# A change to a kernel

A Trainium2 kernel in Tile for eight cores. Each change is traced through the code before it is run; then its result is given, and at the end why.

## The inputs

From the reference program:

~~~python
kernel_name = 'mk_conv_preact_d2_conv_nchw256_0dce19'
~~~

The reference program's inputs, by name, type and shape, before any split over the cores:

~~~text
x: bfloat16 [16, 256, 64, 64]
L0_conv_W_qkv: bfloat16 [384, 256]
L0_conv_W_out: bfloat16 [256, 128]
L0_conv_b_out: bfloat16 [256]
L0_conv_g_norm: bfloat16 [256]
L0_conv_g_out: bfloat16 [256]
L1_conv_w_qkv: bfloat16 [768, 256]
L1_conv_w_dw: bfloat16 [768, 1, 5, 5]
L1_conv_w_pw: bfloat16 [96, 8, 8]
L1_conv_w_proj: bfloat16 [256, 512]
L1_conv_bn_gamma: bfloat16 [256]
L1_conv_bn_beta: bfloat16 [256]
L1_conv_bn_mean: bfloat16 [256]
L1_conv_bn_var: bfloat16 [256]
~~~

## The kernel

This version passes the check below.

~~~python
import contextlib
import ml_dtypes
import numpy as np
import concourse.bass as bass
import concourse.tile as tile
from concourse import mybir
from concourse.libnrt import ArmIdentity
from concourse.kernels.custom_comms.operand import get_peer_info
DT = mybir.dt
BF = DT.bfloat16
F32 = DT.float32
AF = mybir.ActivationFunctionType
ALU = mybir.AluOpType
AX = mybir.AxisListType
POOL = mybir.EngineType.Pool
CORES = ("core_a", "core_b", "hbm")
GROUPS = [list(range(8))]
NIMG = 2
OUT_CHUNKS = 4
OUT_PX = 4096 // OUT_CHUNKS
STAGE = 546
FIRST_STORES = 8
FIRST_SENDS = 4
def input_shard_spec():
    return {
        "x": (CORES, None, None, None),
        "L1_conv_w_dw": (CORES, None, None, None),
        "L1_conv_w_pw": (CORES, None, None),
    }
def _tap_selection():
    s = np.zeros((100, 2, 24, 32), np.float32)
    for half in range(2):
        for q in range(24):
            r, yo, xo = q // 8, (q % 8) // 4, q % 4
            for ys in range(2):
                for xs in range(4):
                    ky, kx = 2 * r + ys - yo, 4 * half + xs - xo
                    if 0 <= ky < 5 and 0 <= kx < 5:
                        for c in range(4):
                            s[c * 25 + ky * 5 + kx, half, q, c * 8 + ys * 4 + xs] = 1.0
    return s
def _block_mask(n):
    i = np.arange(128) // n
    return (i[:, None] == i[None, :]).astype(np.float32)
class Kernel:
    def __init__(self, tc, ins, outs):
        self.tc, self.nc, self.ins, self.out = tc, tc.nc, ins, outs[0]
        self.flip = 0
    def act(self, out, in_, func=AF.Copy, **kw):
        return self.nc.scalar.activation(out, in_, func, **kw)
    def evict_biased(self, out, in_, bias):
        self.flip ^= 1
        if self.flip:
            self.act(out, in_, AF.Identity, bias=bias)
        else:
            self.nc.vector.tensor_scalar(out, in_, bias, None, ALU.add)
    def transpose(self, out, in_):
        k = in_.shape[0]
        self.nc.tensor.transpose(out, in_, self.ident[0:k, 0:k])
    def column(self, pool, name, n):
        nc = self.nc
        t = pool.tile([128, n], BF, name=f"{name}_b")
        nc.sync.dma_start(out=t[:], in_=self.ins[name][:].rearrange("(b p) -> p b", p=128))
        f = self.const.tile([128, n], F32, name=f"{name}_f")
        nc.vector.tensor_copy(f[:], t[:])
        return f
    def table(self, name, array, dtype=BF, pool=None, queue=None):
        nc = self.nc
        array = array.astype(ml_dtypes.bfloat16 if dtype == BF else np.float32)
        t = (pool or self.const).tile(list(array.shape), dtype, name=name)
        (queue or nc.scalar).dma_start(out=t[:], in_=nc.inline_tensor(array, name=name + "_src")[:, :])
        return t
    def constants(self):
        nc, const = self.nc, self.const
        self.ident = self.table("ident", np.eye(128))
        self.mean8 = self.table("mean8", _block_mask(8) / 8.0, F32)
        self.ones = const.tile([128, 128], BF, name="ones")
        nc.vector.memset(self.ones[:], 1.0)
        self.eps = const.tile([128, 3], F32, name="eps")
        for i, e in enumerate((1e-5, 1e-12, 1e-15)):
            nc.vector.memset(self.eps[:, i : i + 1], e)
    def late_constants(self):
        self.mask32 = self.table("mask32", _block_mask(32) * 32.0**-0.5, F32, queue=self.nc.sync)
        self.mask8 = self.table("mask8", _block_mask(8), F32, queue=self.nc.sync)
        xs = np.arange(128) % 4
        self.edge = self.table("edge", np.stack([xs >= 2, xs < 2], 1), F32, queue=self.nc.sync)
        head = np.arange(128) // 8
        pick = head[:, None] == np.arange(32)[None, :]
        self.pick = self.table("pick", pick, F32, queue=self.nc.sync)
        self.spread = self.table("spread", np.tile(pick.T, (4, 1)), queue=self.nc.sync)
    def rsqrt(self, out, in_, eps_col, tmp):
        self.act(tmp, in_, AF.Ln, bias=self.eps[:, eps_col : eps_col + 1])
        self.act(out, tmp, AF.Exp, scale=-0.5)
    def conv_weights(self, setup):
        nc, tc, ins = self.nc, self.tc, self.ins
        dw = setup.tile([12, 200], BF, name="dw")
        nc.scalar.dma_start(out=dw[:], in_=ins["L1_conv_w_dw"][:, :, :, :].rearrange("(g c) u a b -> g (c u a b)", g=12))
        pw = setup.tile([96, 8], BF, name="pw")
        nc.scalar.dma_start(out=pw[:], in_=ins["L1_conv_w_pw"][:, :, :].rearrange("g o c -> (g o) c"))
        rep = self.table("rep", np.tile(np.repeat(np.eye(8), 8, 1), (1, 2)), pool=setup)
        sel = self.table("sel", _tap_selection().reshape(100, 1536), pool=setup)
        sel = sel[:].rearrange("k (a b c) -> k a b c", a=2, b=24)
        dwT = setup.tile([100, 2, 12], BF, name="dwT")
        for hf in range(2):
            pt = self.ps_a.tile([128, 1024], BF, name="psa")
            self.transpose(pt[0:100, 0:12], dw[:, 100 * hf : 100 * hf + 100])
            nc.vector.tensor_copy(dwT[:, hf, :], pt[0:100, 0:12])
        pwT = setup.tile([8, 96], BF, name="pwT")
        pt = self.ps_a.tile([128, 1024], BF, name="psa")
        self.transpose(pt[0:8, 0:96], pw[:])
        nc.vector.tensor_copy(pwT[:], pt[0:8, 0:96])
        pr = self.ps_b.tile([128, 512], F32, name="psb")
        nc.tensor.matmul(pr[:, 0:96], rep[:], pwT[:], start=True, stop=True)
        pwr = setup.tile([128, 12, 8], BF, name="pwr")
        nc.vector.tensor_copy(pwr[:], pr[:, 0:96].rearrange("p (g o) -> p g o", g=12))
        ps = self.ps_a.tile([128, 512], F32, name="psa")
        taps = dwT[:].rearrange("k f (h t) -> k f t h", t=3)
        for q in range(24):
            for half in range(2):
                for hf in range(2):
                    row = 64 * half + 32 * hf
                    nc.tensor.matmul(
                        ps[row : row + 32, 12 * q : 12 * q + 12],
                        sel[:, half, q, :],
                        taps[:, hf],
                        start=True,
                        stop=True,
                        tile_position=(0, row),
                    )
        band = setup.tile([128, 3, 4, 24], BF, name="band")
        for t in range(3):
            nc.vector.tensor_copy(band[:, t], ps[:, 0:288].rearrange("p (q t h) -> p t h q", t=3, h=4)[:, t])
        wl = setup.tile([128, 3, 4, 192], BF, name="wl")
        pwv = pwr[:].rearrange("p (h t) o -> p t h o", t=3)
        for t in range(3):
            for h in range(4):
                if t:
                    o = wl[:, t, h].rearrange("p (q o) -> p q o", o=8)
                    i0 = band[:, t, h].unsqueeze(2).to_broadcast([128, 24, 8])
                    i1 = pwv[:, t, h].unsqueeze(1).to_broadcast([128, 24, 8])
                else:
                    o = wl[:, t, h].rearrange("p (r o x) -> p r o x", r=3, o=8)
                    i0 = band[:, t, h].rearrange("p (r x) -> p r x", r=3).unsqueeze(2).to_broadcast([128, 3, 8, 8])
                    i1 = pwv[:, t, h].unsqueeze(1).unsqueeze(3).to_broadcast([128, 3, 8, 8])
                nc.vector.tensor_tensor(o, i0, i1, ALU.mult)
        wp = setup.tile([128, 6, 2, 192], BF, name="wpair")
        for half in range(2):
            for e in range(2):
                nc.sync.dma_start(
                    out=wp[64 * e : 64 * e + 64, :, half, :],
                    in_=wl[64 * half : 64 * half + 64].rearrange("p t (g e) f -> p (t g) e f", e=2)[:, :, e],
                )
        self.wd = self.dram.tile([128, 8, 2304], BF, name="wd")
        gather = contextlib.ExitStack()
        cc = gather.enter_context(tc.collective(replica_groups=GROUPS, shared_outs=[self.wd[:]], sems=1))
        inc = cc.remote_dma_broadcast_einops(
            self.wd[:], wp[:].rearrange("p a b f -> p (a b f)"), remote_sem=cc.sems[0], repeat="R p f -> S p R f"
        )
        def finish():
            cc.wait_inc(cc.sems[0], inc, acquire=[self.wd[:]])
            gather.close()
        return finish
    def weights0(self, setup):
        nc, ins, const, V = self.nc, self.ins, self.const, self.nc.vector
        self.w0 = const.tile([128, 2, 384], BF, name="w0")
        nat = setup.tile([128, 3, 256], BF, name="nat0")
        nc.sync.dma_start(out=nat[:], in_=ins["L0_conv_W_qkv"][:, :].rearrange("(b p) c -> p b c", p=128))
        g_norm = self.column(setup, "L0_conv_g_norm", 2)
        gn16 = const.tile([128, 2], F32, name="gn16")
        V.tensor_scalar(gn16[:], g_norm[:], 16.0, None, ALU.mult)
        for cb in range(2):
            pt = self.ps_a.tile([128, 1024], BF, name="psa")
            for b in range(3):
                self.transpose(pt[:, 128 * b : 128 * b + 128], nat[:, b, 128 * cb : 128 * cb + 128])
            V.tensor_scalar(self.w0[:, cb, :], pt[:, 0:384], gn16[:, cb : cb + 1], None, ALU.mult)
        g_out = self.column(setup, "L0_conv_g_out", 2)
        b_out = self.column(setup, "L0_conv_b_out", 2)
        self.g16 = const.tile([128, 2], F32, name="g16")
        V.tensor_scalar(self.g16[:], g_out[:], 16.0, None, ALU.mult)
        self.b_out = b_out
        self.bg = const.tile([128, 2], F32, name="bg")
        V.tensor_tensor(self.bg[:], b_out[:], self.g16[:], ALU.mult)
        self.wo = const.tile([128, 256], BF, name="wo")
        nat = setup.tile([128, 2, 128], BF, name="nat1")
        nc.sync.dma_start(out=nat[:], in_=ins["L0_conv_W_out"][:, :].rearrange("(b p) c -> p b c", p=128))
        pt = self.ps_a.tile([128, 1024], BF, name="psa")
        for b in range(2):
            self.transpose(pt[:, 128 * b : 128 * b + 128], nat[:, b, :])
        V.tensor_copy(self.wo[:], pt[:, 0:256])
    def weights1(self, setup):
        nc, ins, const, V = self.nc, self.ins, self.const, self.nc.vector
        gamma = self.column(setup, "L1_conv_bn_gamma", 2)
        beta = self.column(setup, "L1_conv_bn_beta", 2)
        mean = self.column(setup, "L1_conv_bn_mean", 2)
        var = self.column(setup, "L1_conv_bn_var", 2)
        tmp = const.tile([128, 2], F32, name="bntmp")
        inv = const.tile([128, 2], F32, name="bninv")
        self.rsqrt(inv[:], var[:], 0, tmp[:])
        V.tensor_tensor(inv[:], inv[:], gamma[:], ALU.mult)
        self.bnb = const.tile([128, 2], F32, name="bnb")
        V.tensor_tensor(tmp[:], mean[:], inv[:], ALU.mult)
        V.tensor_tensor(self.bnb[:], beta[:], tmp[:], ALU.subtract)
        self.w1 = const.tile([128, 2, 3, 2, 128], BF, name="w1")
        nat = setup.tile([128, 6, 256], BF, name="nat2")
        nc.sync.dma_start(out=nat[:], in_=ins["L1_conv_w_qkv"][:, :].rearrange("(b p) c -> p b c", p=128))
        for cb in range(2):
            pt = self.ps_a.tile([128, 1024], BF, name="psa")
            for b in range(6):
                self.transpose(pt[:, 128 * b : 128 * b + 128], nat[:, b, 128 * cb : 128 * cb + 128])
            src = pt[:, 0:768].rearrange("p (u h t d) -> p t u h d", u=2, t=3, d=8)
            for t in range(3):
                V.tensor_copy(self.w1[:, cb, t, :, :].rearrange("p u (h d) -> p u h d", d=8), src[:, t])
        self.wp = const.tile([128, 4, 256], BF, name="wp")
        nat = setup.tile([128, 2, 512], BF, name="nat3")
        nc.sync.dma_start(out=nat[:], in_=ins["L1_conv_w_proj"][:, :].rearrange("(b p) c -> p b c", p=128))
        for ob in range(2):
            V.tensor_scalar(nat[:, ob, :], nat[:, ob, :], inv[:, ob : ob + 1], None, ALU.mult)
        pt = self.ps_a.tile([128, 1024], BF, name="psa")
        for blk in range(4):
            for ob in range(2):
                o = 256 * blk + 128 * ob
                self.transpose(pt[:, o : o + 128], nat[:, ob, 128 * blk : 128 * blk + 128])
        V.tensor_copy(self.wp[:].rearrange("p a b -> p (a b)"), pt[:])
    def follow(self, one, behind):
        order = mybir.DependencyInfo(mybir.DependencyClass.NoSync, mybir.DependencyReason.DATA)
        self.tc.add_manual_dep(one.ins, behind.ins.name, order, reason="order on one queue")
    def group_norm(self, src, ring, spare=None, behind=None):
        nc, V = self.nc, self.nc.vector
        st = self.small.tile([128, 2, 8, 6], F32, name="bnst" + ring)
        mv = self.small.tile([128, 2, 2], F32, name="bnmv" + ring)
        sq = self.small.tile([128, 2], F32, name="gnsq" + ring)
        for cb in range(2):
            first = 4 if cb and spare is not None else 0
            for c in range(first, 8):
                one = V.bn_stats(st[:, cb, c, :], src[:, cb, 512 * c : 512 * c + 512])
                if behind is not None:
                    self.follow(one, behind)
            V.bn_aggr(mv[:, cb, :], st[:, cb, first:, :])
        V.tensor_tensor(sq[:], mv[:, :, 0], mv[:, :, 0], ALU.mult)
        V.tensor_tensor(mv[:, :, 1], mv[:, :, 1], sq[:], ALU.add)
        if spare is not None:
            sums = self.small.tile([128, 2], F32, name="gnsums")
            xh = src[:, 1, 0:2048]
            self.act(spare[:, 0:2048], xh, AF.Copy, scale=1.0 / 2048, accum_out=sums[:, 0:1])
            self.act(spare[:, 2048:4096], xh, AF.Square, scale=2048.0**-0.5, accum_out=sums[:, 1:2])
            V.tensor_tensor(sums[:], sums[:], mv[:, 1, :], ALU.add)
            V.tensor_scalar(mv[:, 1, :], sums[:], 0.5, None, ALU.mult)
        ps = (self.ps_b if ring == "psb" else self.ps_a).tile([128, 512], F32, name=ring)
        nc.tensor.matmul(ps[:, 0:4], self.mean8[:], mv[:].rearrange("p a b -> p (a b)"), start=True, stop=True)
        g = self.small.tile([128, 2, 2], F32, name="gng" + ring)
        V.tensor_copy(g[:].rearrange("p a b -> p (a b)"), ps[:, 0:4])
        V.tensor_tensor(sq[:], g[:, :, 0], g[:, :, 0], ALU.mult)
        V.tensor_tensor(sq[:], g[:, :, 1], sq[:], ALU.subtract)
        V.tensor_scalar(sq[:], sq[:], 0.0, None, ALU.max)
        rstd = self.small.tile([128, 2], F32, name="gnrstd" + ring)
        nb = self.small.tile([128, 2], F32, name="gnnb" + ring)
        tmp = self.small.tile([128, 2], F32, name="gntmp" + ring)
        self.rsqrt(rstd[:], sq[:], 0, tmp[:])
        V.tensor_tensor(nb[:], g[:, :, 0], rstd[:], ALU.mult)
        V.tensor_scalar(nb[:], nb[:], -1.0, None, ALU.mult)
        return rstd, nb
    def load(self, img, X):
        nc = self.nc
        xin = self.ins["x"][img].rearrange("(cb p) h w -> p cb (h w)", p=128)
        for cb in range(2):
            for k in range(2):
                nc.sync.dma_start(out=X[:, cb, 2048 * k : 2048 * k + 2048], in_=xin[:, cb, 2048 * k : 2048 * k + 2048])
    def sum_squares(self, ps, t0, sq):
        for k in range(4):
            for cb in range(2):
                self.nc.tensor.matmul(
                    ps[:, t0 + k : t0 + k + 1],
                    sq[:, cb, 128 * k : 128 * k + 128],
                    self.ones[:, 0:1],
                    start=cb == 0,
                    stop=cb == 1,
                )
    def wide(self, ring, dtype=F32):
        pool = {"psa": self.ps_a, "psb": self.ps_b, "psq": self.ps_q}[ring]
        return pool.tile([128, 512 if dtype == F32 else 1024], dtype, name=ring)
    def layer0_norm(self, img, X):
        self.qT = self.l0.tile([128, 4096], BF, name="qT")
        rstd, nb = self.group_norm(X, "psb", self.qT[:] if img == 0 else None, self.kmaxed if img else None)
        for k in range(4):
            for cb in range(2):
                xc = X[:, cb, 1024 * k : 1024 * k + 1024]
                self.nc.vector.tensor_scalar(xc, xc, rstd[:, cb : cb + 1], nb[:, cb : cb + 1], ALU.mult, ALU.add)
    def layer0(self, img, X):
        nc, V, T = self.nc, self.nc.vector, self.nc.tensor
        xin = self.ins["x"][img].rearrange("(cb p) h w -> p cb (h w)", p=128)
        qT = self.qT
        r_kv, r_q, r_t = ("psb", "psq", "psb") if img else ("psa", "psb", "psq")
        if img == 0:
            V.tensor_copy(self.next_x[:].rearrange("p c (k x) -> p c k x", k=2)[:, :, :, 0], X[:, :, 4094:4096])
        ssq = self.ps_q.tile([128, 512], F32, name="psq")
        lnq = self.small.tile([128, 32], F32, name="lnq")
        iv = self.small.tile([128, 32], F32, name="ivq", bufs=2)
        for c in range(8):
            xc = X[:, :, 512 * c : 512 * c + 512]
            sq = self.l0.tile([128, 2, 512], BF, name="sq", bufs=2)
            self.act(sq[:, 0], xc[:, 0], AF.Square)
            (nc.gpsimd if img else V).tensor_tensor(sq[:, 1], xc[:, 1], xc[:, 1], ALU.mult)
            self.sum_squares(ssq, 4 * c, sq)
            if c % 4 == 3:
                h = slice(16 * (c // 4), 16 * (c // 4) + 16)
                self.rsqrt(iv[:, h], ssq[:, h], 1, lnq[:, h])
        KV = self.l0.tile([128, 32, 258], BF, name="KV")
        V.memset(KV[:, :, 256:258], 1.0)
        K = KV[:, :, 0:128]
        mt = self.l0.tile([128, 8, 128], BF, name="kmax")
        for t4 in range(8):
            psq = self.wide(r_q)
            for pr in range(2):
                ps = self.wide(r_kv)
                for k in range(2):
                    t = 4 * t4 + 2 * pr + k
                    xt = X[:, :, 128 * t : 128 * t + 128]
                    kq = 2 * pr + k
                    for cb in range(2):
                        T.matmul(psq[:, 128 * kq : 128 * kq + 128], xt[:, cb], self.w0[:, cb, 0:128], start=cb == 0, stop=cb == 1)
                        T.matmul(ps[:, 256 * k : 256 * k + 256], xt[:, cb], self.w0[:, cb, 128:384], start=cb == 0, stop=cb == 1)
                    self.act(KV[:, t, 0:256], ps[:, 256 * k : 256 * k + 256], scale=iv[:, t : t + 1])
            qv = psq[:].rearrange("p (a d) -> p a d", d=32)
            mx = self.small.tile([128, 16], F32, name="qmx", bufs=2)
            V.tensor_reduce(mx[:], qv, AX.X, ALU.max)
            qs = self.l0.tile([128, 512], F32, name="qs", bufs=2)[:].rearrange("p (a b) -> p a b", b=32)
            V.tensor_tensor(qs, qv, mx[:].unsqueeze(2).to_broadcast([128, 16, 32]), ALU.subtract)
            eq = self.l0.tile([128, 512], BF, name="eq", bufs=2)[:].rearrange("p (a b) -> p a b", b=32)
            for k in range(4):
                t = 4 * t4 + k
                self.act(
                    eq[:, 4 * k : 4 * k + 4].rearrange("p a b -> p (a b)"),
                    qs[:, 4 * k : 4 * k + 4].rearrange("p a b -> p (a b)"),
                    AF.Exp,
                    scale=iv[:, t : t + 1],
                )
            sm = self.small.tile([128, 16], F32, name="qsum", bufs=2)
            V.tensor_reduce(sm[:], eq, AX.X, ALU.add)
            rs = self.small.tile([128, 16], F32, name="qrec", bufs=2)
            V.reciprocal(rs[:], sm[:])
            normalise = V if img == 0 and t4 < 3 else nc.gpsimd
            normalise.tensor_tensor(eq, eq, rs[:].unsqueeze(2).to_broadcast([128, 16, 32]), ALU.mult)
            pt = self.wide(r_t, BF)
            for k in range(4):
                self.transpose(pt[:, 128 * k : 128 * k + 128], eq[:, 4 * k : 4 * k + 4, :].rearrange("p a b -> p (a b)"))
            V.tensor_copy(qT[:, 512 * t4 : 512 * t4 + 512], pt[:, 0:512])
            if t4 == 3:
                V.tensor_tensor(mt[:], K[:, 0:8], K[:, 8:16], ALU.max)
            elif t4 > 3 and t4 % 2:
                V.tensor_tensor(mt[:], mt[:], K[:, 4 * t4 - 4 : 4 * t4 + 4], ALU.max)
        w = 4
        while w >= 1:
            V.tensor_tensor(mt[:, 0:w], mt[:, 0:w], mt[:, w : 2 * w], ALU.max)
            w //= 2
        pt = self.ps_b.tile([128, 1024], BF, name="psb")
        self.transpose(pt[:, 0:128], mt[:, 0, :])
        km = self.small.tile([128, 1], F32, name="km")
        self.kmaxed = V.tensor_reduce(km[:], pt[:, 0:128], AX.X, ALU.max)
        dg = self.small.tile([128, 128], BF, name="kdiag")
        V.tensor_scalar(dg[:], self.ident[:], km[:, 0:1], None, ALU.mult)
        ps = self.ps_b.tile([128, 512], F32, name="psb")
        T.matmul(ps[:, 0:128], self.ones[:], dg[:], start=True, stop=True)
        mb = self.small.tile([128, 128], BF, name="kmb")
        V.tensor_copy(mb[:], ps[:, 0:128])
        ctx = self.ps_q.tile([128, 512], F32, name="psq")
        for part in range(4):
            Kp = K[:, 8 * part : 8 * part + 8]
            V.tensor_tensor(Kp, Kp, mb[:].unsqueeze(1).to_broadcast([128, 8, 128]), ALU.subtract)
            self.act(Kp, Kp, AF.Exp)
            for t in range(8 * part, 8 * part + 8):
                T.matmul(ctx[:, 0:129], KV[:, t, 0:128], KV[:, t, 128:257], start=t == 0, stop=t == 31)
        rd = self.small.tile([128, 1], F32, name="krec")
        V.reciprocal(rd[:], ctx[:, 128:129])
        cn = self.small.tile([128, 128], BF, name="ctxn")
        V.scalar_tensor_tensor(cn[:], ctx[:, 0:128], rd[:, 0:1], self.mask32[:], ALU.mult, ALU.mult)
        pt = self.ps_b.tile([128, 1024], BF, name="psb")
        self.transpose(pt[:, 0:128], cn[:])
        ct = self.small.tile([128, 128], BF, name="ctxT")
        V.tensor_copy(ct[:], pt[:, 0:128])
        ps = self.ps_b.tile([128, 512], F32, name="psb")
        T.matmul(ps[:, 0:256], ct[:], self.wo[:], start=True, stop=True)
        Mt = self.small.tile([128, 256], BF, name="Mt")
        V.tensor_copy(Mt[:], ps[:, 0:256])
        for c in range(8):
            sl = slice(512 * c, 512 * c + 512)
            xr = self.l0.tile([128, 2, 512], BF, name="xr", bufs=2)
            nc.sync.dma_start(out=xr[:], in_=xin[:, :, sl])
            og = self.l0.tile([128, 2, 512], BF, name="og", bufs=2)
            s2 = self.l0.tile([128, 2, 512], BF, name="sq", bufs=2)
            for ob in range(2):
                ps = self.wide(r_kv)
                T.matmul(ps[:], Mt[:, 128 * ob : 128 * ob + 128], qT[:, sl], start=True, stop=True)
                self.act(s2[:, ob, :], ps[:], AF.Square, bias=self.b_out[:, ob : ob + 1])
                if ob and img == 0:
                    self.act(og[:, ob, :], ps[:], AF.Identity, scale=self.g16[:, ob : ob + 1], bias=self.bg[:, ob : ob + 1])
                else:
                    V.tensor_scalar(og[:, ob, :], ps[:], self.g16[:, ob : ob + 1], self.bg[:, ob : ob + 1], ALU.mult, ALU.add)
            ssq = self.ps_q.tile([128, 512], F32, name="psq")
            self.sum_squares(ssq, 0, s2)
            ln = self.small.tile([128, 4], F32, name="lno", bufs=2)
            iv = self.small.tile([128, 4], BF, name="ivo", bufs=2)
            self.rsqrt(iv[:], ssq[:, 0:4], 1, ln[:])
            ps = self.ps_b.tile([128, 512], F32, name="psb")
            for k in range(4):
                T.matmul(
                    ps[:, 128 * k : 128 * k + 128],
                    iv[:, k : k + 1].to_broadcast([128, 128]),
                    self.ident[:],
                    start=True,
                    stop=True,
                )
            ivb = self.l0.tile([128, 512], BF, name="eq", bufs=2)
            self.act(ivb[:], ps[:])
            for ob in range(2):
                (nc.gpsimd if ob and img == 0 else V).tensor_tensor(og[:, ob, :], og[:, ob, :], ivb[:], ALU.mult)
                (V, nc.gpsimd)[ob].tensor_tensor(X[:, ob, sl], og[:, ob, :], xr[:, ob, :], ALU.add)
    def layer0_second(self):
        self.layer0_norm(1, self.next_x)
        self.layer0(1, self.next_x)
    def kv_weights(self, blk, Tk, Tv):
        nc, V, T = self.nc, self.nc.vector, self.nc.tensor
        acc = self.ps_a.tile([128, 512], F32, name="psa")
        for i in range(32):
            T.matmul(acc[:, 0:129], Tk[:, i, :], Tv[:, i, 0:129], start=i == 0, stop=i == 31)
        kv = self.small.tile([128, 128], BF, name="kvB")
        V.tensor_tensor(kv[:], acc[:, 0:128], self.mask8[:], ALU.mult)
        ks = self.small.tile([128, 1], F32, name="ksum")
        V.tensor_copy(ks[:], acc[:, 128:129])
        D = self.small.tile([128, 32], BF, name=f"D{blk}")
        V.tensor_scalar(D[:], self.pick[:], ks[:, 0:1], None, ALU.mult)
        pt = self.ps_a.tile([128, 1024], BF, name="psa")
        self.transpose(pt[:, 0:128], kv[:])
        kt = self.small.tile([128, 128], BF, name="kvT")
        V.tensor_copy(kt[:], pt[:, 0:128])
        ps = self.ps_a.tile([128, 512], F32, name="psa")
        T.matmul(ps[:, 0:256], kt[:], self.wp[:, blk, :], start=True, stop=True)
        Fw = self.small.tile([128, 256], BF, name=f"F{blk}")
        V.tensor_copy(Fw[:], ps[:, 0:256])
        self.D[blk], self.F[blk] = D, Fw
    def bank(self):
        if self.img:
            return self.ps_b.tile([128, 512], F32, name="psb")
        return self.ps_a.tile([128, 512], F32, name="psa")
    def reciprocals(self, blk, half):
        T = self.nc.tensor
        q = self.Q[blk]
        ps = self.bank()
        for j in range(4):
            px = 2048 * half + 512 * j
            T.matmul(
                ps[32 * j : 32 * j + 32, :], self.D[blk][:], q[:, px : px + 512], start=True, stop=True, tile_position=(0, 32 * j)
            )
        self.act(ps[:], ps[:], AF.Ln, bias=self.eps[:, 2:3])
        r = self.l1.tile([128, 512], BF, name="r1", bufs=2)
        self.act(r[:], ps[:], AF.Exp, scale=-1.0)
        return blk, half, r
    def scale_q(self, blk, half, r):
        V, T = self.nc.vector, self.nc.tensor
        q = self.Q[blk]
        for j in range(4):
            px = 2048 * half + 512 * j
            pr = self.bank()
            T.matmul(
                pr[:], self.spread[32 * j : 32 * j + 32, :], r[32 * j : 32 * j + 32, :], start=True, stop=True, tile_position=(32 * j, 0)
            )
            V.tensor_tensor(q[:, px : px + 512], q[:, px : px + 512], pr[:], ALU.mult)
    def project(self, X, t, u):
        nc, T = self.nc, self.nc.tensor
        st = self.st[self.st_turn]
        self.st_turn ^= 1
        xv = X[:].rearrange("p cb (i y j x) -> p cb y x i j", i=32, y=2, j=16, x=4)
        for y in range(2):
            for x in range(4):
                ps = self.ps_a.tile([128, 512], F32, name="psa")
                for cb in range(2):
                    T.matmul(ps[:], self.w1n[:, cb, t, u, :], xv[:, cb, y, x], start=cb == 0, stop=cb == 1)
                ph, base = self.phase(y, x)
                self.evict_biased(st[:, ph, base : base + 512], ps[:], self.qkvb[:, 2 * t + u : 2 * t + u + 1])
        return st
    def phase(self, y, x):
        return 4 * y + (x + 2) % 4, 17 if x >= 2 else 16
    def pixel_major(self, st, dst, relu):
        for y in range(2):
            for xp in range(2):
                pt = self.ps_a.tile([128, 1024], BF, name="psa")
                for k in range(8):
                    ph, base = self.phase(y, 2 * xp + k // 4)
                    lo = base + 128 * (k % 4)
                    self.transpose(pt[:, 128 * k : 128 * k + 128], st[:, ph, lo : lo + 128])
                n = 8 * (2 * y + xp)
                src = pt[:].rearrange("p (a b) -> p a b", a=8)
                if relu:
                    self.nc.vector.tensor_scalar(dst[:, n : n + 8, 0:128], src, 0.0, None, ALU.max)
                else:
                    self.nc.vector.tensor_copy(dst[:, n : n + 8, 0:128], src)
    def windows(self, st, t, u, part):
        nc = self.nc
        W = self.l1.tile([128, 1536], BF, name="W", bufs=3)
        r0 = 4 * u + 2 * part
        nc.sync.dma_start(
            out=W[:].rearrange("p (r f) -> p r f", r=2), in_=self.wd[:, r0 : r0 + 2, 768 * t : 768 * t + 768]
        )
        G = self.l1.tile([128, 2, 4, STAGE], BF, name="G", bufs=3)
        for k in range(4):
            src = st[64 * part + 16 * k : 64 * part + 16 * k + 16]
            self.last_dma = nc.sync.dma_start(out=G[:, 0, k, :], in_=src)
        nc.gpsimd.tensor_copy(G[:, 1, :, 0:544], G[:, 0, :, 1:545])
        for half in range(2):
            edge = G[:, half, :, 0:544].rearrange("p k (i j) -> p k i j", j=16)[:, :, :, 15 * half]
            self.act(edge, edge, scale=self.edge[:, half : half + 1])
        self.send_first()
        self.drip()
        return G, W
    def conv(self, unit, t, part, dst):
        nc, T = self.nc, self.nc.tensor
        steps = [(half, r) for half in range(2) for r in range(3)]
        G, W = unit
        W = W[:].rearrange("p (g b r f) -> p g b r f", g=4, b=2, r=3)
        for pair in range(2):
            ps = [self.ps_a.tile([128, 512], F32, name="psa") for _ in range(2)]
            if t == 0:
                for n, (half, r) in enumerate(steps):
                    for pl in range(2):
                        for e in range(2):
                            rows = slice(64 * e, 64 * e + 64)
                            T.matmul(
                                ps[e][64 * pl : 64 * pl + 64, :],
                                W[rows, 2 * pair + pl, half, r, :],
                                G[rows, half, 2 * pair + pl, 16 * r : 16 * r + 512],
                                start=n == 0,
                                stop=n == 5,
                                tile_position=(64 * e, 64 * pl),
                            )
                qs = self.l1.tile([128, 2, 512], BF, name="qagg", bufs=2)
                for e in range(2):
                    self.act(qs[:, e, :], ps[e][:], AF.Relu)
                    for pl in range(2):
                        h = 8 * part + 2 * (2 * pair + pl) + e
                        nc.gpsimd.dma_start(
                            out=dst[8 * h : 8 * h + 8, :].rearrange("o (x f) -> o x f", x=8), in_=qs[64 * pl : 64 * pl + 64, e, :]
                        )
                continue
            for m in range(2):
                for k in range(4):
                    for n, (half, r) in enumerate(steps):
                        lo = 16 * (8 * (2 * pair + m) + r)
                        for e in range(2):
                            rows = slice(64 * e, 64 * e + 64)
                            T.matmul(
                                ps[e][:].rearrange("p (m x g o) -> p m x g o", m=2, x=8, g=4)[:, m, :, k, :],
                                G[rows, half, k, lo : lo + 128],
                                W[rows, k, half, r, :],
                                start=n == 0,
                                stop=n == 5,
                                tile_position=(64 * e, 0),
                            )
            for e in range(2):
                o = dst[:, 16 * pair : 16 * pair + 16, 64 * part : 64 * part + 64]
                o = o.rearrange("p x (g e o) -> p x g e o", g=4, e=2)[:, :, :, e, :]
                self.act(o, ps[e][:].rearrange("p (x g o) -> p x g o", x=16, g=4), AF.Relu if t == 1 else AF.Copy)
    def prepare(self, X):
        nc, V, T = self.nc, self.nc.vector, self.nc.tensor
        rstd, nb = self.group_norm(X, "psa")
        nbb = self.small.tile([128, 2], BF, name="nbb")
        V.tensor_copy(nbb[:], nb[:])
        self.w1n = self.l1.tile([128, 2, 3, 2, 128], BF, name="w1n", bufs=2)
        for cb in range(2):
            V.tensor_scalar(self.w1n[:, cb], self.w1[:, cb], rstd[:, cb : cb + 1], None, ALU.mult)
        ps = self.ps_a.tile([128, 512], F32, name="psa")
        for b in range(6):
            for cb in range(2):
                T.matmul(ps[:, b : b + 1], self.w1[:, cb, b // 2, b % 2, :], nbb[:, cb : cb + 1], start=cb == 0, stop=cb == 1)
        self.qkvb = self.small.tile([128, 6], F32, name="qkvb", bufs=2)
        V.tensor_copy(self.qkvb[:], ps[:, 0:6])
    def raw_q(self, st, u):
        for y in range(2):
            for x in range(4):
                ph, base = self.phase(y, x)
                o = self.Q[u][:, 512 * (4 * y + x) : 512 * (4 * y + x) + 512]
                self.nc.vector.tensor_scalar(o, st[:, ph, base : base + 512], 0.0, None, ALU.max)
    def attention(self, xs, second):
        Tk, Tv = self.pm
        self.img = 0
        self.prepare(xs[0])
        stq = self.project(xs[0], 0, 0)
        q0 = self.windows(stq, 0, 0, 0)
        for img in range(NIMG):
            X = xs[img]
            self.img = img
            self.Q = [self.lq.tile([128, 4096], BF, name=f"Q{b}") for b in range(4)]
            self.D, self.F = {}, {}
            for u in range(2):
                q1 = self.windows(stq, 0, u, 1)
                self.raw_q(stq, u)
                r0 = self.reciprocals(2, 0) if u else None
                stk = self.project(X, 1, u)
                k0 = self.windows(stk, 1, u, 0)
                r1 = self.reciprocals(2, 1) if u else None
                self.pixel_major(stk, Tk, True)
                if u:
                    self.scale_q(*r0)
                self.conv(q0, 0, 0, self.Q[2 + u])
                k1 = self.windows(stk, 1, u, 1)
                if img and u:
                    self.await_first(1)
                    self.pending += self.first_stores(1, xs[0][:])
                if u:
                    self.scale_q(*r1)
                stv = self.project(X, 2, u)
                self.pixel_major(stv, Tv, False)
                self.kv_weights(u, Tk, Tv)
                self.conv(q1, 0, 1, self.Q[2 + u])
                v0 = self.windows(stv, 2, u, 0)
                r0 = self.reciprocals(u, 0)
                self.conv(k0, 1, 0, Tk)
                v1 = self.windows(stv, 2, u, 1)
                if img and u == 0:
                    self.await_first(0)
                    self.pending = list(self.first_stores(0, xs[0][:]))
                self.scale_q(*r0)
                r1 = self.reciprocals(u, 1)
                self.conv(k1, 1, 1, Tk)
                self.scale_q(*r1)
                if u == 0:
                    stq = self.project(X, 0, 1)
                    q0 = self.windows(stq, 0, 1, 0)
                self.conv(v0, 2, 0, Tv)
                self.conv(v1, 2, 1, Tv)
                self.kv_weights(2 + u, Tk, Tv)
                if u == 0 and img == 0:
                    second()
            last = [self.reciprocals(3, half) for half in range(2)]
            if img == 0:
                self.prepare(xs[1])
                stq = self.project(xs[1], 0, 0)
                q0 = self.windows(stq, 0, 0, 0)
            for one in last:
                self.scale_q(*one)
            if img == 0:
                self.project_out(0, X, X[:].rearrange("p o (c x) -> p o c x", c=OUT_CHUNKS))
                self.sends = list(range(2 * FIRST_SENDS))
        for one in self.pending:
            self.store(*one, behind=self.last_dma)
        self.pending = []
    def project_out(self, img, X, y):
        nc, V, T = self.nc, self.nc.vector, self.nc.tensor
        for c in range(OUT_CHUNKS):
            for s in range(OUT_PX // 512):
                for ob in range(2):
                    ps = self.ps_a.tile([128, 512], F32, name="psa")
                    for pr in range(4):
                        i = (c * OUT_PX + s * 512) // 128 + pr
                        for blk in range(4):
                            Q = self.Q[blk][:]
                            rhs = Q.rearrange("p (y x i j) -> p i y j x", y=2, x=4, i=32)[:, i]
                            T.matmul(
                                ps[:, 128 * pr : 128 * pr + 128],
                                self.F[blk][:, 128 * ob : 128 * ob + 128],
                                rhs,
                                start=blk == 0,
                                stop=blk == 3,
                            )
                    px = c * OUT_PX + s * 512
                    V.scalar_tensor_tensor(
                        y[:, ob, c, s * 512 : s * 512 + 512], ps[:], self.bnb[:, ob : ob + 1], X[:, ob, px : px + 512], ALU.add, ALU.add
                    )
            if img:
                self.deliver(c, self.rx[c], y[:, :, c], True, own=c == 0)
                px = slice(c * OUT_PX, (c + 1) * OUT_PX)
                for ob in range(2):
                    self.store(self.out_view(1, ob)[0][:, px], y[:, ob, c])
                    self.store(self.out_view(1, ob)[1:8][:, :, px].rearrange("r p x -> p r x"), self.rx[c][:, :, ob, :])
    def deliver(self, n, to_tile, y, wait, own=False):
        tc, cc = self.tc, self.cc
        for arm in tc.SwitchCoreId([POOL], n=128):
            rank = arm.logical % 8
            base = arm.logical - rank
            if rank:
                to = get_peer_info(arm.pa, self.pa[base])
                cc.remote_dma(
                    to_tile[:, rank - 1] if wait else to_tile[rank - 1],
                    y,
                    remote_sem=cc.sems[n],
                    pid=to.peer_pid,
                    routing_id=to.peer_routing_id,
                    dma_engine_mask=to.peer_dma_mask,
                )
            else:
                if own:
                    to = get_peer_info(arm.pa, arm.pa)
                    own = cc.sems[-1]
                    cc.remote_dma(
                        self.own[:],
                        self.ones[:, 0:16],
                        remote_sem=own,
                        pid=to.peer_pid,
                        routing_id=to.peer_routing_id,
                        dma_engine_mask=to.peer_dma_mask,
                    )
                    cc.wait_inc(own, bin(to.peer_dma_mask).count("1"), acquire=[self.own[:]])
                if wait:
                    self.arrive(arm, n, to_tile[:])
    def arrive(self, arm, n, to_tile, sends=1):
        base = arm.logical - arm.logical % 8
        total = sum(bin(get_peer_info(self.pa[base + r], arm.pa).peer_dma_mask).count("1") for r in range(1, 8))
        self.cc.wait_inc(self.cc.sems[n], sends * total, acquire=[to_tile])
    def send_first(self, n=1):
        X = self.first
        for _ in range(min(n, len(self.sends))):
            k = self.sends.pop(0)
            ob, n = divmod(k, FIRST_SENDS)
            piece = slice(n * 4096 // FIRST_SENDS, (n + 1) * 4096 // FIRST_SENDS)
            self.deliver(ob, self.rd[:, :, ob, piece], X[:, ob, piece], False, own=k == 0)
    def await_first(self, ob):
        for arm in self.tc.SwitchCoreId([POOL], n=128):
            if arm.logical % 8 == 0:
                self.arrive(arm, ob, self.rd[:, :, ob], FIRST_SENDS)
    def out_view(self, img, ob):
        return self.out[:, :, :, :].rearrange("(r m) (o p) h w -> m o r p (h w)", m=NIMG, o=2)[img, ob]
    def store(self, out, in_, behind=None):
        one = self.nc.sync.dma_start(out=out, in_=in_, cond=self.is0)
        if behind is not None:
            self.follow(one, behind)
    def first_stores(self, ob, y):
        n = 4096 // FIRST_STORES
        yield self.out_view(0, ob)[0], y[:, ob]
        for c in range(FIRST_STORES):
            px = slice(n * c, n * c + n)
            yield self.out_view(0, ob)[1:8][:, :, px], self.rd[:, :, ob, px]
    def drip(self):
        for _ in range(min(3, len(self.pending))):
            self.store(*self.pending.pop(0), behind=self.last_dma)
    def run(self):
        tc, nc = self.tc, self.nc
        pid = nc.sync.partition_id()
        self.is0 = pid == 0
        self.pa = {ArmIdentity(k, n=128).logical: ArmIdentity(k, n=128).pa for k in range(128)}
        with (
            nc.allow_low_precision(reason="bf16 activations"),
            tc.tile_pool(name="dram", bufs=1, space=bass.MemoryType.DRAM) as self.dram,
            tc.sbuf_pool(name="const", bufs=1) as self.const,
            tc.sbuf_pool(name="small", bufs=1) as self.small,
            tc.sbuf_pool(name="xbuf", bufs=1) as xbuf,
            tc.sbuf_pool(name="lq", bufs=1) as self.lq,
            tc.psum_pool(name="ps_a", bufs=5) as self.ps_a,
            tc.psum_pool(name="ps_b", bufs=2) as self.ps_b,
            tc.psum_pool(name="ps_q", bufs=1) as self.ps_q,
        ):
            self.rd = self.dram.tile([7, 128, 2, 4096], BF, name="rd")
            self.own = self.dram.tile([128, 16], BF, name="own")
            xs = [xbuf.tile([128, 2, 4096], BF, name=f"X{i}") for i in range(NIMG)]
            self.load(0, xs[0])
            nc.scalar.preload_act_table_set("natural_log_exp_and_others")
            self.constants()
            with tc.sbuf_pool(name="l0", bufs=1) as self.l0:
                with tc.sbuf_pool(name="setup", bufs=1) as setup:
                    self.next_x = xs[1]
                    self.layer0_norm(0, xs[0])
                    gathered = self.conv_weights(setup)
                    self.weights0(setup)
                    self.late_constants()
                    self.layer0(0, xs[0])
                    self.load(1, xs[1])
                    self.weights1(setup)
                    gathered()
                with (
                    tc.sbuf_pool(name="l1", bufs=1, reuse_waits="tile") as self.l1,
                    tc.collective(replica_groups=GROUPS, shared_outs=[self.rd[:], self.own[:]], sems=3, alternate_barrier_sems=True) as self.cc,
                ):
                    self.st = [self.l1.tile([128, 8, STAGE], BF, name=f"st{i}") for i in range(2)]
                    self.st_turn = 0
                    self.pm = (self.l1.tile([128, 32, 128], BF, name="Tk"), self.l1.tile([128, 32, 130], BF, name="Tv"))
                    for s in self.st:
                        nc.vector.memset(s[:, :, 0:17], 0.0)
                        nc.vector.memset(s[:, :, 528:STAGE], 0.0)
                    nc.gpsimd.memset(self.pm[1][:, :, 128:130], 1.0)
                    self.pending, self.sends, self.first = [], [], xs[0]
                    self.attention(xs, self.layer0_second)
            with tc.sbuf_pool(name="receive", bufs=1, reuse_waits="tile") as receive:
                self.rx = [receive.tile([128, 7, 2, OUT_PX], BF, name=f"rx{c}") for c in range(OUT_CHUNKS)]
                with tc.collective(
                    replica_groups=GROUPS,
                    shared_outs=[r[:] for r in self.rx] + [self.own[:]],
                    sems=OUT_CHUNKS + 1,
                    alternate_barrier_sems=True,
                ) as self.cc:
                    y = xs[0][:].rearrange("p a b -> p (a b)").rearrange("p (c o x) -> p o c x", c=OUT_CHUNKS, o=2)
                    self.project_out(1, xs[1], y)
def kernel(tc, ins, outs):
    Kernel(tc, ins, outs).run()
~~~

## The check

Each version is built for the chip and then run in the instruction-level simulator with its race detector on. The run must end, and the outputs must be finite and agree with the reference within bounds. A version can fail by a data race, a semaphore race, a deadlock, NaN or inf, wrong values, a read of memory that it has not written, or a refusal by the build. The simulator fills memory that was never written with NaN and refuses most reads of bytes that still belong to an earlier tile. Tile gives a tile its slot at its first write; tiles of one tag take their slots in the order in which the code first writes them, while other ready work may be reordered; a deadlock over slots is found when the kernel is built. The race detector takes semaphore waits and drains, with what follows from them, as order. Queue order serves between TensorE's matmuls and transposes, except in the row-tile case below; on another engine it does not order a compute instruction's write after an earlier compute instruction's read, whatever the distance. It also counts as data races, when nothing orders them, two engines on one PSUM bank and 32-partition quadrant, reads included; two matmuls from different row tiles of one tiling mode into one bank and quadrant; and two Pool instructions in which different Q7 cores both read or both write the same 16 partitions, the cores being counted from each operand's start partition. A wait on an engine's compute instruction covers its earlier compute instructions. Most reads of SBUF or PSUM bytes last written under another tensor's name are refused, padding included.

## Change 1, to the kernel above

~~~diff
--- before.py
+++ after.py
@@ -504,13 +504,22 @@
         for k in range(4):
             src = st[64 * part + 16 * k : 64 * part + 16 * k + 16]
             self.last_dma = nc.sync.dma_start(out=G[:, 0, k, :], in_=src)
-        nc.gpsimd.tensor_copy(G[:, 1, :, 0:544], G[:, 0, :, 1:545])
-        for half in range(2):
-            edge = G[:, half, :, 0:544].rearrange("p k (i j) -> p k i j", j=16)[:, :, :, 15 * half]
-            self.act(edge, edge, scale=self.edge[:, half : half + 1])
+        self.loaded.append(G)
         self.send_first()
         self.drip()
         return G, W
+    def shift(self, evicted=None, sent=None):
+        if not self.loaded:
+            return
+        G = self.loaded.pop(0)
+        one = self.nc.gpsimd.tensor_copy(G[:, 1, :, 0:544], G[:, 0, :, 1:545])
+        if sent is not None:
+            self.follow(one, sent)
+        for half in range(2):
+            edge = G[:, half, :, 0:544].rearrange("p k (i j) -> p k i j", j=16)[:, :, :, 15 * half]
+            one = self.act(edge, edge, scale=self.edge[:, half : half + 1])
+            if evicted is not None:
+                self.follow(one, evicted)
     def conv(self, unit, t, part, dst):
         nc, T = self.nc, self.nc.tensor
         steps = [(half, r) for half in range(2) for r in range(3)]
@@ -533,12 +542,14 @@
                             )
                 qs = self.l1.tile([128, 2, 512], BF, name="qagg", bufs=2)
                 for e in range(2):
-                    self.act(qs[:, e, :], ps[e][:], AF.Relu)
+                    evicted = self.act(qs[:, e, :], ps[e][:], AF.Relu)
                     for pl in range(2):
                         h = 8 * part + 2 * (2 * pair + pl) + e
-                        nc.gpsimd.dma_start(
+                        sent = nc.gpsimd.dma_start(
                             out=dst[8 * h : 8 * h + 8, :].rearrange("o (x f) -> o x f", x=8), in_=qs[64 * pl : 64 * pl + 64, e, :]
                         )
+                if pair == 0:
+                    self.shift(evicted, sent)
                 continue
             for m in range(2):
                 for k in range(4):
@@ -557,7 +568,9 @@
             for e in range(2):
                 o = dst[:, 16 * pair : 16 * pair + 16, 64 * part : 64 * part + 64]
                 o = o.rearrange("p x (g e o) -> p x g e o", g=4, e=2)[:, :, :, e, :]
-                self.act(o, ps[e][:].rearrange("p (x g o) -> p x g o", x=16, g=4), AF.Relu if t == 1 else AF.Copy)
+                evicted = self.act(o, ps[e][:].rearrange("p (x g o) -> p x g o", x=16, g=4), AF.Relu if t == 1 else AF.Copy)
+            if pair == 0:
+                self.shift(evicted)
     def prepare(self, X):
         nc, V, T = self.nc, self.nc.vector, self.nc.tensor
         rstd, nb = self.group_norm(X, "psa")
@@ -584,6 +597,7 @@
         self.prepare(xs[0])
         stq = self.project(xs[0], 0, 0)
         q0 = self.windows(stq, 0, 0, 0)
+        self.shift()
         for img in range(NIMG):
             X = xs[img]
             self.img = img
@@ -774,6 +788,7 @@
                         nc.vector.memset(s[:, :, 0:17], 0.0)
                         nc.vector.memset(s[:, :, 528:STAGE], 0.0)
                     nc.gpsimd.memset(self.pm[1][:, :, 128:130], 1.0)
+                    self.loaded = []
                     self.pending, self.sends, self.first = [], [], xs[0]
                     self.attention(xs, self.layer0_second)
             with tc.sbuf_pool(name="receive", bufs=1, reuse_waits="tile") as receive:
~~~

### Trace

1. The diff, hunk by hunk.
- Hunk 1: `windows` loses the GpSimd copy `G[:, 0, :, 1:545]` → `G[:, 1, :, 0:544]` and the two edge activations. It appends `G` to `self.loaded`. The new `shift` pops the oldest `G` and issues those three instructions, with optional NoSync edges. Touches tag `G` (bufs=3, `[128, 2, 4, 546]` bf16) and `self.edge`.
- Hunk 2: `conv`, t == 0: names the Relu `evicted` and the GpSimd DMA `sent`; calls `shift(evicted, sent)` after pair 0. Touches `qagg`, `psa`, `Q`.
- Hunk 3: `conv`, t != 0: calls `shift(evicted)` after pair 0.
- Hunk 4: one `self.shift()` after the first `windows`.
- Hunk 5: `self.loaded = []`.

2. Who writes half 1 of `G`. The DMAs write only `G[:, 0, k, :]`. Half 1 is written only by the copy in `shift`. `conv` reads both halves in each pair, since `steps` runs `half in range(2)`. So the shift of a `G` must be traced before the pair-0 matmuls of the `conv` that uses it. The question is whether the FIFO keeps one unit ahead.

3. The queue by hand, image 0, u = 0.
- `windows` q0: loaded = [q0]; `self.shift()` pops q0: [].
- `windows` q1, k0: [q1, k0].
- `conv(q0)`: q0 already shifted; pops q1: [k0].
- `windows` k1: [k0, k1].
- `conv(q1)`: shifted; pops k0: [k1].
- `windows` v0: [k1, v0].
- `conv(k0)`: shifted; pops k1: [v0].
- `windows` v1: [v0, v1].
- `conv(k1)`: shifted; pops v0: [v1].
- `if u == 0`: `windows` q0': [v1, q0'].
- `conv(v0)`: shifted; pops v1: [q0'].
- `conv(v1)`: shifted; pops q0': [].
Every `conv` of this trip finds its unit shifted, and q0' is ready for u = 1.

4. Image 0, u = 1. The list starts empty with q0' shifted, as in step 3.
- q1, k0 appended; `conv(q0')` pops q1; k1 appended; `conv(q1)` pops k0; v0 appended; `conv(k0)` pops k1; v1 appended; `conv(k1)` pops v0: [v1].
- `if u == 0:` is false, so no new unit is appended.
- `conv(v0)` pops v1: [].
- `conv(v1)`: `if not self.loaded: return`. Nothing is popped.
The one-ahead lead is spent here.

5. The turn between images. After `last = [...]`:
`if img == 0: self.prepare(xs[1]); stq = self.project(xs[1], 0, 0); q0 = self.windows(stq, 0, 0, 0)`.
This appends q0'': loaded = [q0'']. Hunk 4 put `self.shift()` only after the `windows` before the image loop; none follows this one. `scale_q` and `project_out` do not call `shift`.

6. Image 1, u = 0. `windows` q1 and k0: [q0'', q1, k0]. Then `self.conv(q0, 0, 0, self.Q[2 + u])` runs with q0'' unshifted. For pair 0, `steps` n = 3, 4, 5 have half = 1, and the matmul reads `G[rows, 1, 2 * pair + pl, 16 * r : 16 * r + 512]`: k = 0 and 1, columns 0:512, 16:528, 32:544. The copy that writes those bytes is traced only afterwards, at `if pair == 0: self.shift(evicted, sent)`. It also follows `sent`, which depends on those matmuls through `ps` and `qs`. The read therefore comes before the write on every schedule.

7. What those bytes hold. Allocations of tag `G`: one before the loop, six in u = 0 (q1, k0, k1, v0, v1, q0'), five in u = 1. That makes 12, so q0'' is the thirteenth, with three slots. Its slot was given at the first DMA into half 0. Half 1 of that slot still holds what the copy wrote for an earlier `G` tile. The bytes are finite, but they belong to an earlier tile, and the simulator refuses such a read. No NaN fill is involved, because the slot was written before.

8. The rest of image 1. The lag persists: `conv(q0'')` pops q0'', `conv(q1)` pops q1, and so on, each shifting its own unit after pair 0. Pair 0 of each reads stale half 1 and an unmasked edge column in half 0. For t != 0 each pair loops `for k in range(4)`, so all four k are read stale in pair 0. Wrong values would follow, but only after the read in step 6.

9. Can the build deadlock over `G` slots? `windows` k1 is traced after `conv(q0)`, so at most three units are live: q0, q1, k0, then q1, k0, k1, and later v0, v1, q0'. The lifetimes end at each unit's own `conv`, unchanged by the move, since each shift lies before or inside that `conv`. In image 1 the shift of q0'' needs no new slot. Three slots suffice.

10. Do the new edges close a cycle? `follow(one, sent)` puts the GpSimd copy behind a GpSimd DMA; `follow(one, evicted)` puts ScalarE behind ScalarE. Both point from a later-traced instruction to an earlier one. In image 0, `sent` depends on the matmuls of the current unit, which was shifted earlier. The popped unit's DMAs were traced earlier on the sync queue and need only `st` and a slot freed by a previous `conv`. In image 1, the copy waits on the pair-0 matmuls as readers, and pair 1 waits on the copy: a chain, not a loop. `self.follow` already takes `one.ins` from a DMA (`self.last_dma`) and from a VectorE result (`self.kmaxed`), and the printed lines do not show the return of `activation`; a refusal there is not established.

11. The switch blocks. `send_first` now comes in `windows` without the copy before it. Its `SwitchCoreId([POOL])` arms touch `X`, `rd`, `own` and `ones`, not `G`. Semaphore counts in `arrive` depend on the number of sends, eight in all, and `windows` is called as often as before. No wait is removed with the moved block.

12. Races in image 0. The copy reads `G[:, 0, :, 1:545]`, and the half-0 activation then rewrites column j = 0 in place; the copy precedes it in `shift`, and Tile tracks that read-then-write across engines. Operands, partitions and engines equal those of the old block: SBUF only for GpSimd, all 128 partitions. No PSUM access is added, and no tile changes size.

13. Weighing. Image 0 runs with every unit shifted in time, and no build refusal or deadlock follows from steps 9 to 11. The first certain fault is step 6: the half-1 matmul of `conv(q0, 0, 0, ...)` in image 1, u = 0, reads `G[rows, 1, 0, 0:512]` while it still holds an earlier tile's data. It is no race, since the later write is ordered after the read. The simulator should stop there, ahead of any comparison of values.

Verdict before the run: it reads memory that it has not written, or goes out of bounds (chance of passing: 3 in 100).

### Result

The version read memory that it had not written, or went out of bounds.

~~~text
concourse.bass_interp.WorkerFailure: Worker process crashed during simulation: 1 (exit code 1), 2 (exit code 1), 3 (exit code 1), 4 (exit code 1), 5 (exit code 1), 6 (exit code 1), 7 (exit code 1), 8 (exit code 1)
Worker 1 raised RuntimeError: Attempt to read data for sbuf tensor G_4943 (id: 375) accessed memory that's potentially conflicting with
- G_3721 (line 503, id: 343)
(The other workers' errors are in this exception's `raised`, and on stderr.)
~~~

## Trying a fix

Steps 5 and 6 found this fault: G_4943 is likely the turn's unit, read in half 1 while G_3721 (line 503, the `G` allocation) still owns the slot's bytes. A repair must shift that unit right after its `windows` call, as hunk 4 does before the loop.

~~~diff
--- before.py
+++ after.py
@@ -649,4 +649,5 @@
                 stq = self.project(xs[1], 0, 0)
                 q0 = self.windows(stq, 0, 0, 0)
+                self.shift()
             for one in last:
                 self.scale_q(*one)
~~~

The list is empty at the turn, so the new call pops exactly the unit just loaded. Image 1 then repeats the queue of image 0, with each unit shifted before its `conv`. The call adds no edge and no tile, and its place matches the original kernel's copy. The remaining risk is a race or a wrong value in image 1 or the output stage, which the early stop may have hidden. Chance of passing: 90 in 100.

The patched version passed the check.

The run confirms that one `self.shift()` at the turn cures the fault, and the check reports no other; the patched version was not run on a chip. "must shift that unit right after its `windows` call" is too strict: any shift of it before `conv(q0, ...)` would serve by the code. It gives up the deferral for that unit, whose copy and edge activations again carry no `follow` edge. No other place needs mending.

## Why change 1 failed

The deciding rule comes from the check: most reads of bytes that still belong to an earlier tile are refused. The message names no reading instruction, but the patched version issues the same shifts for the first twelve tiles, and the first `G` read before its copy is the thirteenth. In the passing kernel the copy stood inside `windows`, ahead of every `conv`. By the code a chip would be harmed too, as the matmuls would take another window's data (not run).

The trace in hindsight. The forecast was right, and steps 5 and 6 decided it. The count 1 + 6 + 5 = 12 recounts correctly. Two statements are inexact, and neither affects the verdict. Step 2 says half 1 is written only by the copy, but the edge activation with `half = 1` also rewrites column j = 15 of it in place. Step 10 says `follow` takes `one.ins` from `self.last_dma` and `self.kmaxed`, but both are passed as `behind`. Step 10 left the return of `activation` open as unprinted; the build completed, which settles that doubt and the slot and cycle questions of steps 9 and 10. Step 7 did not identify the earlier tile; the message names it G_3721, without saying which unit it is. The lag of step 8 is the same fault continued (not run), and the patched version does not have it.

To carry over. When part of a tile's preparation is deferred through a first-in first-out list, walk the pushes and pops across the outer loop's boundary and check that each tile is popped before its first reader. An empty list alone does no harm: it also runs empty at the end of u = 0 in image 0, where the next reader's tile has already been popped. A priming call placed before the loop must be repeated where the next reader's own tile would otherwise still be in the list, unless the reader itself pops its tile first.
